# A change to a kernel

A Trainium2 kernel in raw Bass. Each change is traced through the code before it is run; then its result is given, and at the end why.

## The inputs

From the reference program:

~~~python
kernel_name = 'mk_xattn_ffn_d1_seqx_r4_f50d2b'
~~~

The reference program's inputs, by name, type and shape:

~~~text
x: float32 [8, 256, 512]
ctx_2048: float32 [8, 256, 512]
mask_Bx1x2048_fk1: float32 [8, 1, 512]
L0_xattn_Wq: float32 [256, 256]
L0_xattn_bq: float32 [256]
L0_xattn_Wk: float32 [256, 256]
L0_xattn_bk: float32 [256]
L0_xattn_Wv: float32 [256, 256]
L0_xattn_bv: float32 [256]
L0_ffn_gate_w: float32 [8, 512]
L0_ffn_w1: float32 [8, 704, 512]
L0_ffn_w2: float32 [8, 512, 352]
~~~

## The kernel

This version passes the check below. Parts that the changes do not touch are left out, as marked.

~~~python
from contextlib import ExitStack
import numpy as np
import concourse.bass as bass
from concourse import mybir
F32 = mybir.dt.float32
BF16 = mybir.dt.bfloat16
U32 = mybir.dt.uint32
I32 = mybir.dt.int32
ALU = mybir.AluOpType
ACT = mybir.ActivationFunctionType
X = mybir.AxisListType.X
B, C, T = 8, 256, 512
H, D = 16, 16
P = 128
UNITS = B * C // P
UH = P // D
NEG = 1.0e6
SCALE = 1.0 / float(np.sqrt(D))
EPS = 1e-5
E, I = 8, 352
# ... lines 21 to 26 left out
BIAS_ROW = D * len(PAIRS)
MAX_ROW = BIAS_ROW + 1
GROUP = 32
RAW_ROWS = BIAS_ROW + 1
ALL_ROWS = MAX_ROW + 3
# ... lines 32 to 34 left out
WRING = 3
ICHUNKS = [(0, 128), (128, 128), (256, 96)]
# ... lines 37 to 43 stand in the diff
    return 0 <= n < UNITS
def half(n):
    return n % 2
# ... lines 47 to 52 left out
class Count:
    def __init__(self, sem, events, step=1):
        self.sem, self.step, self.no = sem, step, {}
        if callable(events):
            events = [(n, name) for n in range(FIRST, LAST + 1) for name in events(n)]
        for event in events:
            self.no[event] = len(self.no) + 1
    def at(self, n, name, back=0):
        no = self.no.get((n, name))
        return None if no is None or no <= back else (no - back) * self.step
# ... lines 63 to 78 stand in the diff
        max_ = [(n, ("max", m)) for m in pairs_of(n, s)]
        ev += max_[:1]
        if s == 7 and has(n - 2):
            ev.append((n, "ranks"))
# ... lines 83 to 95 stand in the diff
    return [(s, j) for s in range(8) for j in range(4)] if has(n) else []
def build(nc, x, ctxt, mask, maskc, maskd, wq, wk, wv, bq, bk, bv, gate, w1, w2, ident, ut, iotas, out):
    top = ExitStack()
    with top:
        def dram(name, shape, dt):
            return nc.dram_tensor(name, shape, dt, kind="Internal").ap()
        stack_d = dram("stack_d", [2, 2, len(PAIRS), D, UH, T], BF16)
        mf_d = dram("mf_d", [2, T], F32)
        mrow_d = dram("mrow_d", [B, 2, 4, T], BF16)
        pv_d = dram("pv_d", [2, 2, 4, 32, T], F32)
        recip_d = dram("recip_d", [2, UH, T], F32)
# ... lines 107 to 111 left out
        idf = ksb("idf", [P, P], F32)
# ... lines 113 to 120 left out
        def load_expert(eng, e, chunk):
            at = (e % WRING) * WN
            if chunk < 4:
                o = at + chunk * 2 * I
                eng.dma_start(wring[:, o:o + 2 * I], w1[e, chunk * P:chunk * P + P, :]
# ... lines 126 to 135 left out
        experts(nc, load_expert, wring, weights_in, out, routed_d, idf, tab, ends, pairi)
def attention(nc, load_expert, x, ctxt, mask, maskc, maskd, wq, wk, wv, bq, bk, bv, gate, ident, ut, iotas,
              out, stack_d, mf_d, mrow_d, pv_d, recip_d, routed_d, idf, counts, io, tab, ends, pairi, pad):
    st = ExitStack()
    with st:
        def sb(name, shape, dt=F32):
            return st.enter_context(nc.sbuf_tensor(name, shape, dt))
        def sem(name):
            return st.enter_context(nc.semaphore(name))
        upper = sb("upper", [P, P], BF16)
# ... lines 146 to 161 left out
        qkf = sb("qkf", [P, 2, 2, T])
        rest = sb("rest", [P, 2, T])
        parts = sb("parts", [P, 2, 3, T], BF16)
        qk = [sb(f"qk{i}", [P, 2, UH, T], BF16) for i in range(2)]
        qs, ks = ([t[:, side] for t in qk] for side in range(2))
        vp = [sb(f"vp{i}", [P, 4, UH, 32]) for i in range(2)]
# ... lines 168 to 175 stand in the diff
        rb = sb("rb", [P, T])
        xr = sb("xr", [P, T])
# ... lines 178 to 190 left out
        vt = sb("vt", [P, 4, P])
        utf = sb("utf", [P, P])
        before = sb("before", [P, E], BF16)
        first = sb("first", [1, E], BF16)
        junk = sb("junk", [P, 2, E])
        f = sb("f", [P, 6, E])
# ... lines 197 to 203 stand in the diff
        posf = sb("posf", [P, 2])
        pos = sb("pos", [P, 2, 2], U32)
        tiles = [st.enter_context(nc.psum_tensor(f"tile{i}", [P, 2, T], F32)) for i in range(NSLOT)]
        sc = [st.enter_context(nc.psum_tensor(f"sc{i}", [P, T], F32)) for i in range(NSC)]
        pvb = st.enter_context(nc.psum_tensor("pvb", [P, T], F32))
# ... lines 209 to 212 left out
        const_loaded = sem("const_loaded")
        const_made = sem("const_made")
        mask_made = sem("mask_made")
        mf_kept = sem("mf_kept")
        qf_in = sem("qf_in")
# ... lines 218 to 221 left out
        def of(ahead, *names):
            return lambda n: list(names) if has(n + ahead) else []
        ready = Count(sem("tile_ready"), TILES)
        drained = Count(sem("tile_drained"), [t for t in TILES if t[1] != "xT"])
        xt_out = Count(sem("xt_out"), of(-2, "xT"))
        scored = Count(sem("scored"), step_events)
        exped = Count(sem("exped"), step_events)
        pved = Count(sem("pved"), of(0, *range(8)))
        pv_out = Count(sem("pv_out"), of(0, 0, 1))
        pv_kept = [Count(sem(f"pv_kept{g}"), of(0, "g"), 16) for g in range(2)]
        x_in = [Count(sem(f"x_in{h}"), lambda n, h=h: ["x"] if has(n + 5) and half(n + 5) == h else [], 16)
                for h in range(2)]
        ctx_in = Count(sem("ctx_in"), lambda n: ["c"] if half(n) and has(n + 3) else [], 32)
        stats = Count(sem("stats"), of(5, "s", "a"))
        rstd = Count(sem("rstd"), of(5, "eps", "pow"))
        normed = Count(sem("normed"), of(5, "n"))
        split = [Count(sem(f"split{side}"), of(3 - side, 0, 1, 2, 3)) for side in range(2)]
# ... lines 239 to 246 stand in the diff
        post_in = Count(sem("post_in"), of(-1, "p"), 32)
        rb_in = Count(sem("rb_in"), of(-1, "rb"), 16)
        post = Count(sem("post"), of(-1, "mul", "x1"))
        x1_kept = Count(sem("x1_kept"), of(-2, "x"), 16)
        stats2 = Count(sem("stats2"), of(-2, "s", "a"))
        rstd2 = Count(sem("rstd2"), of(-2, "eps", "pow"))
        normed2 = Count(sem("normed2"), of(-2, 0, 1))
        choice = Count(sem("choice"), of(-2, "v8", "i8", "i8f", "sel", "selb"))
        gate_exp = Count(sem("gate_exp"), of(-2, "e"))
        place = Count(sem("place"), of(-2, "p0", "pos"))
        summed = Count(sem("summed"), of(-3, "s"))
        counted = sem("counted")
        weight = Count(sem("weight"), of(-3, "t", "ex1", "w0", "w1"))
        routed = Count(sem("routed"), of(-3, 0, 1), 16)
# ... lines 261 to 267 left out
        const = ((idf[:, :], ident),
                 (wv_s[:, :, :], wv.rearrange("(c p) o -> p c o", p=P)),
                 (bv_s[:, :], bv.rearrange("(o c) -> o c", o=1).broadcast_to([P, C])),
                 (mc[:, :, :], maskc),
                 (utf[:, :], ut),
                 (gate_s[:, :, :], gate.rearrange("(c p) e -> p c e", p=P)),
                 (md[:, :, :], maskd))
        CONST = 16 * len(const)
        MADE = 6
# ... lines 277 to 284 stand in the diff
                w = u + 3
                rows_ = slice(batch(w) * C, batch(w) * C + C)
                if (due := ready.at(u - 1, "v")) is not None:
                    sp.wait_ge(ready.sem, due)
                if (due := drained.at(u - 3, "k")) is not None:
                    sp.wait_ge(drained.sem, due)
                sp.dma_start(cin[:, parity(w)], ctxt[rows_, :].rearrange("(c p) t -> p c t", p=P)
                             ).then_inc(ctx_in.sem, 16)
                sp.dma_start(mb[:, parity(w), :], mask[batch(w):batch(w) + 1, :].broadcast_to([P, T])
                             ).then_inc(ctx_in.sem, 16)
            def load_x(u):
                w = u + 5
                if (due := normed.at(u - 2, "n")) is not None:
                    sp.wait_ge(normed.sem, due)
                sp.dma_start(xin[:, half(w), :], x[rows(w), :]).then_inc(x_in[half(w)].sem, 16)
            def stack(w, g):
                if (due := scored.at(w - 2, (4 * g + 3, 3))) is not None:
                    sp.wait_ge(scored.sem, due)
                heads = slice(4 * g, 4 * g + 4)
                sp.dma_start(qk[half(w)][0:BIAS_ROW, :, heads, :],
                             stack_d[half(w), :, :, :, heads, :].rearrange("s i d h t -> (i d) s h t")
                             ).then_inc(stacked[g].sem, 16)
                sp.dma_start(qk[half(w)][BIAS_ROW:BIAS_ROW + 1, :, heads, :],
                             mrow_d[batch(w):batch(w) + 1]).then_inc(stacked[g].sem, 16)
            def keep_split(u, side):
                w = u + 3 - side
                if (due := stacked[1].at(w - 3, "g")) is not None:
                    sp.wait_ge(stacked[1].sem, due)
                sp.wait_ge(split[side].sem, split[side].at(u, 3))
                for first, n, part in RUNS:
                    if side == 0:
                        src = parts[:, 0, part:part + 1, :].broadcast_to([P, n, T])
                    else:
                        src = parts[:, 1, 0:n, :]
                    sp.dma_start(stack_d[half(w), side, first:first + n].rearrange("i d h t -> (d h) i t"), src
                                 ).then_inc(split_kept[side].sem, 16)
            def store_product(u, g):
                sp.wait_ge(pv_out.sem, pv_out.at(u, g))
                if (due := den_in.at(u - 1, "d")) is not None:
                    sp.wait_ge(den_in.sem, due)
                if (due := post_in.at(u - 1, "p")) is not None:
# ... lines 326 to 332 left out
            def load_product(u):
# ... lines 334 to 337 left out
                if (due := rec_made.at(u - 1, "r")) is not None:
                    sp.wait_ge(rec_made.sem, due)
                sp.dma_start(den[:, :], product[:, D, :].rearrange("h (j t) -> h j t", t=32)
                              ).then_inc(den_in.sem, 16)
                if (due := post.at(u - 1, "x1")) is not None:
                    sp.wait_ge(post.sem, due)
                sp.dma_start(num[:, :], product[:, 0:D, :]).then_inc(post_in.sem, 16)
# ... lines 345 to 349 left out
            def load_recip(u):
                sp.wait_ge(rec_kept.sem, rec_kept.at(u, "k"))
                if (due := post.at(u - 1, "mul")) is not None:
# ... lines 353 to 365 stand in the diff
                if u and has(u + 1):
                    stack(u + 1, 1)
                if half(u) and has(u + 3):
                    load_ctx(u)
                if has(u + 5):
                    load_x(u)
                for n in (2 * u - 2, 2 * u - 1):
                    if 0 <= n < WRING * CHUNKS:
# ... lines 374 to 387 stand in the diff
                    sp.wait_ge(split_kept[0].sem, split_kept[0].at(u - 1, "k"))
                    sp.wait_ge(split_kept[1].sem, split_kept[1].at(u, "k"))
# ... lines 390 to 392 left out
                if has(u - 1):
                    load_recip(u)
# ... lines 395 to 401 stand in the diff
                                 ).then_inc(padded, 16)
                sp.dma_start(out[TOKENS:TOKENS + P, :], pad[:, 0:T]).then_inc(padded, 16)
            load_x(-5)
            load_x(-4)
            load_ctx(-3)
            sp.wait_ge(mask_made, 2)
            sp.dma_start(mf_d[:, :], mf[:, :, :]).then_inc(mf_kept, 16)
# ... lines 409 to 418 stand in the diff
                             ).then_inc(mrow_kept, 16)
            keep_split(-3, 0)
            keep_split(-2, 1)
# ... lines 422 to 424 left out
            sp.wait_ge(split_kept[1].sem, split_kept[1].at(-2, "k"))
            stack(0, 0)
# ... lines 427 to 441 stand in the diff
                    sp.wait_ge(const_made, MADE)
# ... lines 443 to 452 left out
        def _(pool):
            def ones_of(h):
                pool.memset(ks[h][96:128, :, :], 1.0).then_inc(ones_made, 1)
                pool.wait_ge(ones_made, 2 * h + 1)
                pool.memset(vp[h][:, :, :, D:], 1.0).then_inc(ones_made, 1)
                pool.wait_ge(ones_made, 2 * h + 2)
            def values_out(u):
                w = u + 1
                pool.wait_ge(const_loaded, CONST)
                pool.wait_ge(drained.sem, drained.at(u, "v"))
                if (due := pved.at(u - 1, 7)) is not None:
                    pool.wait_ge(pved.sem, due)
                pool.tensor_tensor(vp[half(w)][:, :, :, 0:D],
                                   vt[:, :, :].rearrange("p c (h d) -> p c h d", d=D),
                                   mc[:, batch(w), :].rearrange("p (c a b) -> p c a b", a=1, b=1)
                                   .broadcast_to([P, 4, UH, D]), ALU.mult).then_inc(vmade.sem, 1)
            def scatter(u):
                v = u - 3
                pool.wait_ge(const_made, MADE)
                pool.wait_ge(ready.sem, ready.at(u - 1, "ranks"))
                pool.tensor_tensor(before[:, :], before[:, :], selb[:, :], ALU.add).then_inc(summed.sem, 1)
                pool.tensor_copy(xa[:, half(v), :, T + 1:T + 2],
                                 io[:, 80 + v:81 + v].rearrange("p (a o) -> p a o", a=1)
                                 .broadcast_to([P, 2, 1])).then_inc(weight.sem, 1)
# ... lines 477 to 493 left out
            def batch_rstd(u):
                at = ln[:, half(u + 5), :]
                pool.wait_ge(stats.sem, stats.at(u, "a"))
                pool.tensor_scalar(at[:, 9:10], at[:, 7:8], EPS, None, ALU.add).then_inc(rstd.sem, 1)
                pool.wait_ge(rstd.sem, rstd.at(u, "eps"))
                pool.tensor_tensor(at[:, 8:9], at[:, 9:10], io[:, 1:2], ALU.pow).then_inc(rstd.sem, 1)
# ... lines 500 to 504 left out
            def part(u, side):
                w = u + 3 - side
                src = qkf[:, half(w), side, :]
                done = split[side]
                at = u - side
                pool.wait_ge(drained.sem, drained.at(at, "qk"[side]))
                if (due := split_kept[side].at(u - 1, "k")) is not None:
# ... lines 512 to 522 left out
            def residual(u):
# ... lines 524 to 528 left out
                if (due := x1_kept.at(u - 1, "x")) is not None:
                    pool.wait_ge(x1_kept.sem, due)
                if (due := normed2.at(u - 1, 1)) is not None:
# ... lines 532 to 535 left out
            batch_rstd(-5)
            batch_rstd(-4)
# ... lines 538 to 553 stand in the diff
                    values_out(u)
                if has(u - 3):
                    scatter(u)
                if has(u + 5):
                    batch_rstd(u)
                if has(u + 3):
                    part(u, 0)
# ... lines 561 to 564 left out
        def _(act):
            def product_out(u, g):
                act.wait_ge(pved.sem, pved.at(u, 4 * g + 3))
                if (due := pv_kept[g].at(u - 1, "g")) is not None:
                    act.wait_ge(pv_kept[g].sem, due)
                nc.scalar.activation(ov[:, g, :], pvb[:, :], ACT.Copy).then_inc(pv_out.sem, 1)
            def transposed_out(u):
                act.wait_ge(ready.sem, ready.at(u, "xT"))
                if (due := drained.at(u - 1, "logits")) is not None:
                    act.wait_ge(drained.sem, due)
                nc.scalar.activation(xt[:, :, :], tiles[TILE_NO[u, "xT"] % NSLOT][:, 0, :]
                                     .rearrange("p (c o) -> p c o", c=4), ACT.Copy).then_inc(xt_out.sem, 1)
            def gate_weight(u):
                act.wait_ge(choice.sem, choice.at(u, "v8"))
                if (due := weight.at(u, "w1")) is not None:
# ... lines 580 to 582 left out
            def unit(u):
                for s in range(8):
                    for j in range(4):
                        if has(u):
                            act.wait_ge(scored.sem, scored.at(u, (s, j)))
                            if j == 0 and (due := pved.at(u, s, back=2)) is not None:
                                act.wait_ge(pved.sem, due)
                            nc.scalar.activation(pr[s % 2][:, j, :], sc[(32 * u + 4 * s + j) % NSC][:, :],
# ... lines 591 to 599 left out
            for dst, src, loaded in early:
# ... lines 601 to 607 stand in the diff
        @block.vector
        def _(dve):
            def batch_stats(u, step):
                w = u + 5
                if not has(w):
                    return
                at = ln[:, half(w), :]
                if step == 0:
                    dve.wait_ge(x_in[half(w)].sem, x_in[half(w)].at(u, "x"))
                    if (due := normed.at(u - 2, "n")) is not None:
                        dve.wait_ge(normed.sem, due)
                    dve.bn_stats(at[:, 0:6], xin[:, half(w), :]).then_inc(stats.sem, 1)
                if step == 1:
                    dve.wait_ge(stats.sem, stats.at(u, "s"))
                    dve.bn_aggr(at[:, 6:8], at[:, 0:6]).then_inc(stats.sem, 1)
            def normalize(u):
                w = u + 5
                if not has(w):
                    return
                at = ln[:, half(w), :]
                dve.wait_ge(rstd.sem, rstd.at(u, "pow"))
                if (due := ready.at(w - 7 + half(w + 1), "q")) is not None:
                    dve.wait_ge(ready.sem, due)
                dve.tensor_scalar(xh[:, parity(w), half(w), :], xin[:, half(w), :], at[:, 6:7], at[:, 8:9],
                                  ALU.subtract, ALU.mult).then_inc(normed.sem, 1)
            def token_normalize(u, j):
                v = u - 2
                if not has(v):
                    return
                dve.wait_ge(rstd2.sem, rstd2.at(u, "pow"))
                if j == 0 and (due := routed.at(u - 1, 1)) is not None:
                    dve.wait_ge(routed.sem, due)
                dve.tensor_scalar(xa[:, half(v), j, 0:T], x1[:, half(v), :], l2[:, 6:7], l2[:, 8:9],
                                  ALU.subtract, ALU.mult).then_inc(normed2.sem, 1)
            def token_stats(u, step):
                v = u - 2
                if not has(v):
                    return
                if step == 0:
                    dve.wait_ge(post.sem, post.at(u - 1, "x1"))
                    if (due := normed2.at(u - 1, 1)) is not None:
                        dve.wait_ge(normed2.sem, due)
                    dve.bn_stats(l2[:, 0:6], x1[:, half(v), :]).then_inc(stats2.sem, 1)
                if step == 1:
                    dve.wait_ge(stats2.sem, stats2.at(u, "s"))
                    dve.bn_aggr(l2[:, 6:8], l2[:, 0:6]).then_inc(stats2.sem, 1)
            def reciprocals(u, step):
# ... lines 655 to 659 left out
                if step == 1:
                    dve.wait_ge(rec_made.sem, rec_made.at(u, "r"))
                    if (due := rec_kept.at(u - 1, "k")) is not None:
# ... lines 663 to 665 left out
            def tile_of(u, name):
                dve.wait_ge(ready.sem, ready.at(u, name))
                return tiles[TILE_NO[u, name] % NSLOT]
            def maximum(u, j):
# ... lines 670 to 696 stand in the diff
                    return
                if step == 0:
                    dve.tensor_copy(lg[:, :], tile_of(u, "logits")[:, 0, 0:E]).then_inc(drained.sem, 1)
                if step == 1:
                    dve.wait_ge(drained.sem, drained.at(u, "logits"))
                    if (due := gate_exp.at(u - 1, "e")) is not None:
# ... lines 703 to 710 left out
                if step == 4:
                    dve.wait_ge(choice.sem, choice.at(u, "i8f"))
                    dve.tensor_tensor(sel[:, :, :], io[:, 8:16].rearrange("p (a e) -> p a e", a=1)
                                      .broadcast_to([P, 2, E]),
                                      i8f[:, 0:2].rearrange("p (j o) -> p j o", o=1).broadcast_to([P, 2, E]),
                                      ALU.is_equal).then_inc(choice.sem, 1)
                if step == 5:
                    dve.wait_ge(choice.sem, choice.at(u, "sel"))
                    if (due := summed.at(u, "s")) is not None:
                        dve.wait_ge(summed.sem, due)
                    dve.tensor_tensor(selb[:, :], sel[:, 0, :], sel[:, 1, :], ALU.add).then_inc(choice.sem, 1)
            def rows_of(u, step):
# ... lines 723 to 725 left out
                if step == 0:
                    t = tile_of(u, "ranks")
                    for j in range(2):
                        dve.scalar_tensor_tensor(out=junk[:, j, :], in0=sel[:, j, :], scalar=1.0,
                                                 in1=t[:, 0, 0:E], op0=ALU.mult, op1=ALU.mult,
                                                 accum_out=posf[:, j:j + 1]
                                                 ).then_inc((place, drained)[j].sem, 1)
                if step == 1:
                    dve.wait_ge(place.sem, place.at(u, "p0"))
                    dve.wait_ge(drained.sem, drained.at(u, "ranks"))
                    if (due := routed.at(u - 1, 1)) is not None:
                        dve.wait_ge(routed.sem, due)
                    dve.tensor_copy(pos[:, half(v), :], posf[:, :]).then_inc(place.sem, 1)
            def projection_out(u, side):
                w = u + 3
                if not has(w):
                    return
                t = tile_of(u, "qk"[side])
                dve.wait_ge(ctx_in.sem, ctx_in.at(w - 3 - half(w), "c"))
                if (due := split[side].at(u - 2 + side, 1)) is not None:
                    dve.wait_ge(split[side].sem, due)
                dve.scalar_tensor_tensor(
                    out=qkf[:, half(w), side, :], in0=t[:, 0, :],
                    scalar=bqk[:, side, half(w):half(w) + 1], in1=mb[:, parity(w), :],
                    op0=ALU.add, op1=ALU.mult).then_inc(drained.sem, 1)
            def values_out(u):
                w = u + 1
                if not has(w):
                    return
                t = tile_of(u, "v")
                if (due := vmade.at(u - 1, "v")) is not None:
                    dve.wait_ge(vmade.sem, due)
                dve.tensor_tensor(vt[:, :, :], t[:, 0, :].rearrange("p (c o) -> p c o", c=4),
# ... lines 759 to 803 stand in the diff
                at_ = [0]
# ... lines 805 to 820 left out
                num_n = io[0:1, 32:32 + NT].rearrange("p (n o) -> p n o", o=1).broadcast_to(nt_e)
# ... lines 822 to 825 left out
                do(dve.tensor_tensor(g0, g2, f[0:1, CUM:CUM + 1, :].broadcast_to(nt_e), ALU.is_ge))
                do(dve.tensor_tensor(g1, g0, f[0:1, SEG:SEG + 1, :].broadcast_to(nt_e), ALU.mult))
# ... lines 828 to 844 left out
            def key_parts(u):
                w = u + 2
                src = qkf[:, half(w), 1, :]
                dve.wait_ge(drained.sem, drained.at(u - 1, "k"))
# ... lines 849 to 858 left out
            dve.memset(pad[:, 0:T + 1], 0.0).then_inc(const_made, 1)
            dve.memset(ones[:, :], 1.0).then_inc(const_made, 1)
            dve.memset(before[:, :], 0.0).then_inc(const_made, 1)
            for u in (-5, -4):
                batch_stats(u, 0)
                batch_stats(u, 1)
            normalize(-5)
            normalize(-4)
            dve.wait_ge(io_in, 16)
            dve.tensor_copy(first[:, :], io[0:1, 16:24]).then_inc(const_made, 1)
            dve.tensor_scalar(pad[:, T + 1:T + 2], io[:, 0:1], float(TOKENS), None, ALU.add
                              ).then_inc(const_made, 1)
# ... lines 871 to 875 left out
            projection_out(-3, 0)
            dve.wait_ge(wk_in, 32)
            projection_out(-3, 1)
            dve.tensor_copy(mrow[:, 0, :], mall[:, :]).then_inc(mask_made, 1)
            dve.tensor_scalar(mrow[:, 1, :], mall[:, :], 1.0, NEG / SCALE, ALU.subtract, ALU.mult
                              ).then_inc(mask_made, 1)
# ... lines 882 to 910 stand in the diff
            dve.tensor_copy(counts[:, :], tiles[0][:, 0, 0:E]).then_inc(counted, 1)
# ... lines 912 to 914 left out
        def _(pe):
            def slot(u, name):
                i = TILE_NO[u, name]
                if i >= NSLOT:
                    last = TILES[i - NSLOT]
                    if last[1] == "xT":
                        pe.wait_ge(xt_out.sem, xt_out.at(*last))
                    else:
                        pe.wait_ge(drained.sem, drained.at(*last))
                return tiles[i % NSLOT]
            def scores(u, s, j):
                g, c = s // 4, s % 4
                h = 4 * g + j
# ... lines 928 to 934 stand in the diff
                                 ks[half(u)][0:ALL_ROWS, h, c * P:c * P + P],
                                 qs[half(u)][0:ALL_ROWS, h, :], start=True, stop=True
                                 ).then_inc(scored.sem, 1)
# ... lines 938 to 944 stand in the diff
                    last = nc.tensor.matmul(t[:, i, :], qs[half(w)][0:RAW_ROWS, h, c * P:c * P + P],
                                            ks[half(w)][0:RAW_ROWS, h, :], start=True, stop=True)
# ... lines 947 to 958 stand in the diff
                if s == 0:
                    pe.wait_ge(vmade.sem, vmade.at(u - 1, "v"))
                    if (due := pv_out.at(u - 1, 1)) is not None:
# ... lines 962 to 965 left out
                for i in range(4):
                    last = nc.tensor.matmul(pvb[32 * i:32 * i + 32, :], vp[half(u)][:, c, 4 * g + i, :],
                                            pr[s % 2][:, i, :], start=(c == 0), stop=(c == 3))
                last.then_inc(pved.sem, 1)
            def project(u, side):
                w = u + 3
                if not has(w):
                    return
                t = slot(u, "qk"[side])
                if side == 0:
                    pe.wait_ge(normed.sem, normed.at(w - 4 - half(w), "n"))
                else:
                    pe.wait_ge(ctx_in.sem, ctx_in.at(w - 3 - half(w), "c"))
                weight, source = ((wq_s, xh), (wk_s, cin))[side]
                for c in range(2):
                    last = nc.tensor.matmul(t[:, 0, :], weight[:, c, half(w) * P:half(w) * P + P],
                                            source[:, parity(w), c, :], start=(c == 0), stop=(c == 1))
                last.then_inc(ready.sem, 1)
            def values(u):
                w = u + 1
                if not has(w):
                    return
                t = slot(u, "v")
                for s in range(4):
                    for c in range(2):
                        last = nc.tensor.matmul(t[:, 0, s * P:s * P + P],
                                                cin[:, parity(w), c, s * P:s * P + P],
                                                wv_s[:, c, half(w) * P:half(w) * P + P],
                                                start=(c == 0), stop=(c == 1))
                last.then_inc(ready.sem, 1)
            def transpose_tokens(u):
# ... lines 997 to 999 left out
                t = slot(u, "xT")
                for c in range(4):
                    last = nc.tensor.transpose(t[:, 0, c * P:c * P + P],
                                               xa[:, half(u), 0, c * P:c * P + P], idf[:, :])
                last.then_inc(ready.sem, 1)
            def logits(u):
# ... lines 1006 to 1008 left out
                t = slot(u, "logits")
                for c in range(4):
                    last = nc.tensor.matmul(t[:, 0, 0:E], xt[:, c, :], gate_s[:, c, :],
                                            start=(c == 0), stop=(c == 3))
                last.then_inc(ready.sem, 1)
            def ranks(u):
# ... lines 1015 to 1017 left out
                t = slot(u, "ranks")
                if (due := summed.at(u, "s")) is not None:
                    pe.wait_ge(summed.sem, due)
                nc.tensor.matmul(t[:, 0, 0:E], ones[0:1, :], first[:, :], start=True, stop=False)
# ... lines 1022 to 1033 stand in the diff
                    if has(u):
                        scores(u, s, 0)
                        scores(u, s, 1)
                    for m in todo[:1]:
                        raw_scores(u, m)
# ... lines 1039 to 1045 left out
                    if s == 7:
                        ranks(u)
# ... lines 1048 to 1056 stand in the diff
                        project(u, 0)
                    if s == 4:
                        transpose_tokens(u)
# ... lines 1060 to 1066 stand in the diff
            project(-3, 0)
            pe.wait_ge(wk_in, 32)
# ... lines 1069 to 1088 stand in the diff
            pe.wait_ge(drained.sem, drained.total())
            nc.tensor.matmul(tiles[0][:, 0, 0:E], ones[:, :], before[:, :], start=True, stop=True).then_inc(counted, 1)
def experts(nc, load_expert, wring, weights_in, out, routed_d, idf, tab, ends, pairi):
    st = ExitStack()
    with st:
        def sb(name, shape, dt=F32):
            return st.enter_context(nc.sbuf_tensor(name, shape, dt))
        def sem(name):
            return st.enter_context(nc.semaphore(name))
# ... lines 1098 to 1101 left out
        at = sb("at", [P, len(ICHUNKS), P])
# ... lines 1103 to 1149 left out
        def _(dve):
# ... lines 1151 to 1195 left out
            last = last_tile(dve)
# ... lines 1197 to 1232 left out
        def _(pe):
            count = pairs(pe)
            def transpose_rows(n, k):
# ... lines 1236 to 1238 left out
                for c in range(4):
                    last = nc.tensor.transpose(xtp[:, c * P:c * P + P], xl[:, k, c * P:c * P + P], idf[:, :])
                last.then_inc(xt_ready, 1)
            def project(k, off, dst, o, done):
                for c in range(4):
                    last = nc.tensor.matmul(dst[:, 0:I], xt[k][:, c, :],
                                            wring[:, bass.ds(off + (c * 2 * I + o), I)],
                                            start=(c == 0), stop=(c == 3))
                last.then_inc(done, 1)
# ... lines 1248 to 1256 left out
            def transpose_act(n, k):
# ... lines 1258 to 1260 left out
                for c, (o, w) in enumerate(ICHUNKS):
                    last = nc.tensor.transpose(atp[0:w, c * P:c * P + P], ac[:, k, o:o + w], idf[:, :])
                last.then_inc(at_ready, 1)
            def down(n, k):
# ... lines 1265 to 1268 left out
                for c, (o, w) in enumerate(ICHUNKS):
                    last = nc.tensor.matmul(dp[:, :], at[0:w, c, :], wring[0:w, bass.ds(off + (W1N + c * T), T)],
                                            start=(c == 0), stop=(c == len(ICHUNKS) - 1))
                last.then_inc(down_done, 1)
# ... lines 1273 to 1284 left out
            last = last_tile(pe)
# ... lines 1286 to 1325 left out
~~~

## The check

Each version is built for the chip and then run in the instruction-level simulator with its race detector on. The run must end, and the outputs must be finite and agree with the reference within bounds. A version can fail by a data race, a semaphore race, a deadlock, NaN or inf, wrong values, a read of memory that it has not written, or a refusal by the build. The simulator fills memory that was never written with NaN and refuses most reads of bytes that still belong to an earlier tile.

## Change 1, to the kernel above

~~~diff
--- before.py
+++ after.py
@@ -37,7 +37,7 @@
 FIRST, LAST = -5, UNITS + 2
 CHUNKS = 6
 NPAIR = 16
-LEAD = 4
+LAG = 4
 NSLOT = 2
 NSC = 3
 def has(n):
@@ -63,16 +63,16 @@
     def total(self):
         return self.step * len(self.no)
 def pairs_of(n, s):
-    first = LEAD + 2 * s
-    if first < NPAIR:
-        return [first, first + 1] if has(n + 1) else []
-    return [first - NPAIR, first - NPAIR + 1] if has(n + 2) else []
+    first = 2 * s - LAG
+    if first < 0:
+        return [first + NPAIR, first + NPAIR + 1] if has(n) else []
+    return [first, first + 1] if has(n + 1) else []
 def unit_of(n, m):
-    return n + 1 if m >= LEAD else n + 2
+    return n if m >= NPAIR - LAG else n + 1
 def fillers(n, s):
     return ((["v"] if s == 1 and has(n + 1) else []) + (["q"] if s == 3 and has(n + 3) else [])
             + (["xT"] if s == 4 and has(n - 2) else []) + (["logits"] if s == 5 and has(n - 2) else [])
-            + (["maxT"] if s == 6 and has(n + 1) else []) + (["k"] if s == 7 and has(n + 3) else []))
+            + ([("maxT", 1)] if s == 2 and has(n) else []) + ([("maxT", 0)] if s == 6 and has(n + 1) else []) + (["k"] if s == 7 and has(n + 3) else []))
 def tile_events(n):
     ev = []
     for s in range(8):
@@ -83,13 +83,12 @@
         ev += max_[1:]
         ev += [(n, name) for name in fillers(n, s)]
         if n == 0 and s == 0:
+            ev.append((-1, "k"))
+        if n == 0 and s == 2:
             ev.append((-1, "q"))
-        if n == 0 and s == 2:
-            ev.append((-1, "k"))
     return ev
-FIRST_TILES = ([(-3, "q"), (-3, "k"), (-2, "q"), (-2, "k")] + [(-2, ("max", m)) for m in range(LEAD)]
-               + [(-1, ("max", m)) for m in range(LEAD, NPAIR)] + [(-1, "maxT"), (-1, ("max", 0)), (-1, ("max", 1)),
-               (-1, "v"), (-1, ("max", 2)), (-1, ("max", 3))])
+FIRST_TILES = ([(-3, "q"), (-3, "k"), (-2, "q"), (-2, "k")] + [(-1, ("max", m)) for m in range(8)]
+               + [(-1, "v"), (-1, ("maxT", 0))] + [(-1, ("max", m)) for m in range(8, NPAIR - LAG)])
 TILES = FIRST_TILES + [tile for n in range(LAST + 1) for tile in tile_events(n)]
 TILE_NO = {tile: i for i, tile in enumerate(TILES)}
 def step_events(n):
@@ -168,8 +167,8 @@
         pr = [sb(f"pr{i}", [P, 4, T]) for i in range(2)]
         ov = sb("ov", [P, 2, T])
         mx = sb("mx", [P, 2, 32])
-        mxr = sb("mxr", [32, P])
-        mxt = sb("mxt", [32, 3, P], BF16)
+        mxr = sb("mxr", [16, P])
+        mxt = sb("mxt", [16, 3, P], BF16)
         den = sb("den", [P, 32])
         rec = sb("rec", [P, 2, 32])
         num = sb("num", [P, T])
@@ -197,7 +196,7 @@
         fi = sb("fi", [P, 2, E], I32)
         padrow = sb("padrow", [1, E], I32)
         ge = sb("ge", [1, 3, NT * E])
-        qf = pr[0][:, :, :].rearrange("p (g s) t -> p g s t", g=2)
+        qf = pr[0][:, 0:2, :]
         mf = ge[:, :, :].rearrange("o a b -> o (a b)")[:, 0:2 * T].rearrange("o (s t) -> o s t", s=2)
         tf = sb("tf", [1, 8, NT])
         pairf = sb("pairf", [1, 2])
@@ -239,8 +238,8 @@
         split_kept = [Count(sem(f"split_kept{side}"), of(3 - side, "k"), 3 * 16) for side in range(2)]
         stacked = [Count(sem(f"stacked{g}"), of(2 - g, "g"), 32) for g in range(2)]
         vmade = Count(sem("vmade"), of(1, "v"))
-        maxsplit = Count(sem("maxsplit"), of(1, "p0", "p1", "p2"))
-        maxrows = Count(sem("maxrows"), of(1, "m"), 48)
+        maxsplit = Count(sem("maxsplit"), lambda n: [(g, i) for g in (1, 0) if has(n + 1 - g) for i in range(3)])
+        maxrows = Count(sem("maxrows"), lambda n: [g for g in (1, 0) if has(n + 1 - g)], 48)
         den_in = Count(sem("den_in"), of(-1, "d"), 16)
         rec_made = Count(sem("rec_made"), of(-1, "r", "m"))
         rec_kept = Count(sem("rec_kept"), of(-1, "k"), 16)
@@ -277,8 +276,8 @@
         def heads_in(eng, heads):
             eng.wait_ge(drained.sem, drained.at(-3, "k"))
             for h in heads:
-                at = GROUP * (h % 4)
-                eng.dma_start(qf[at:at + D, h // 4, :, :], qkf[h::UH, 0, :, :]).then_inc(qf_in, 16)
+                at = GROUP * h
+                eng.dma_start(qf[at:at + D, :, :], qkf[h::UH, 0, :, :]).then_inc(qf_in, 16)
         @block.sync
         def _(sp):
             def load_ctx(u):
@@ -353,13 +352,13 @@
                     sp.wait_ge(post.sem, due)
                 sp.dma_start(rb[:, :], recip_d[half(u - 1)].rearrange("h (o t) -> h o t", o=1)
                               .broadcast_to([UH, D, T])).then_inc(rb_in.sem, 16)
-            def keep_maxima(u):
-                w = u + 1
-                sp.wait_ge(maxsplit.sem, maxsplit.at(u, "p2"))
-                if (due := scored.at(u - 1, (7, 3))) is not None:
+            def keep_maxima(u, g):
+                w = u + 1 - g
+                sp.wait_ge(maxsplit.sem, maxsplit.at(u, (g, 2)))
+                if (due := scored.at(w - 2, (4 * g + 3, 3))) is not None:
                     sp.wait_ge(scored.sem, due)
                 for i in range(3):
-                    sp.dma_start(qs[half(w)][MAX_ROW + i:MAX_ROW + i + 1, :, :]
+                    sp.dma_start(qs[half(w)][MAX_ROW + i:MAX_ROW + i + 1, 4 * g:4 * g + 4, :]
                                  .rearrange("o h (c t) -> o (h c) t", t=P), mxt[:, i, :]
                                  ).then_inc(maxrows.sem, 16)
             def unit(u):
@@ -374,14 +373,17 @@
                         load_expert(sp, n // CHUNKS, n % CHUNKS)
                 if has(u - 1):
                     store_product(u - 1, 1)
-                if u == 0:
-                    keep_split(-1, 0)
                 if has(u + 2):
                     keep_split(u, 1)
+                if u == 0:
+                    keep_maxima(0, 1)
+                    keep_split(-1, 0)
                 if has(u - 1):
                     load_product(u)
                 if has(u - 2):
                     store_x1(u)
+                if u and has(u):
+                    keep_maxima(u, 1)
                 if has(u - 1):
                     store_recip(u)
                 if has(u + 2):
@@ -395,7 +397,7 @@
                 if has(u + 3):
                     keep_split(u, 0)
                 if has(u + 1):
-                    keep_maxima(u)
+                    keep_maxima(u, 0)
             def pads():
                 for i in range(4):
                     sp.dma_start(routed_d[E * CAP + i * P:E * CAP + (i + 1) * P, :], pad[:, :]
@@ -409,10 +411,9 @@
             load_x(-3)
             load_x(-2)
             sp.wait_ge(mf_kept, 16)
-            for g in range(2):
-                sp.dma_start(qf[D::GROUP, g, :, :], mf_d.rearrange("(o s) t -> o s t", o=1).broadcast_to([4, 2, T])
-                             ).then_inc(qf_in, 16)
-            heads_in(sp, range(4))
+            sp.dma_start(qf[D::GROUP, :, :], mf_d.rearrange("(o s) t -> o s t", o=1).broadcast_to([4, 2, T])
+                         ).then_inc(qf_in, 16)
+            heads_in(sp, range(2))
             sp.wait_ge(mask_made, 4)
             for side in range(2):
                 sp.dma_start(mrow_d[:, side], mrow[:, side:side + 1, :].broadcast_to([B, 4, T])
@@ -427,15 +428,15 @@
             stack(0, 1)
             keep_split(-2, 0)
             load_ctx(-1)
-            load_x(-1)
             keep_split(-1, 1)
+            keep_maxima(-1, 0)
             sp.wait_ge(ones_made, 3)
             sp.wait_ge(split_kept[0].sem, split_kept[0].at(-2, "k"))
             sp.wait_ge(split_kept[1].sem, split_kept[1].at(-1, "k"))
             for g in range(2):
                 sp.wait_ge(stacked[g].sem, stacked[g].at(g - 2, "g"))
                 stack(1, g)
-            keep_maxima(-1)
+            load_x(-1)
             for u in range(LAST + 1):
                 unit(u)
                 if u == 1:
@@ -538,16 +539,17 @@
             pool.wait_ge(normed.sem, normed.at(-4, "n"))
             ones_of(1)
             part(-3, 0)
-            batch_rstd(-3)
-            batch_rstd(-2)
             part(-2, 0)
             part(-1, 1)
             values_out(-1)
-            batch_rstd(-1)
-            part(-1, 0)
+            batch_rstd(-3)
+            batch_rstd(-2)
             for u in range(LAST + 1):
                 if has(u + 2):
                     part(u, 1)
+                if u == 0:
+                    part(-1, 0)
+                    batch_rstd(-1)
                 if has(u - 2):
                     token_rstd(u)
                 if has(u + 1):
@@ -601,7 +603,7 @@
                 act.dma_start(dst, src).then_inc(loaded, 16)
             for dst, src in const:
                 act.dma_start(dst, src).then_inc(const_loaded, 16)
-            heads_in(act, range(4, 8))
+            heads_in(act, range(2, 4))
             act.wait_ge(const_made, MADE)
             for u in range(FIRST, LAST + 1):
                 unit(u)
@@ -670,27 +672,28 @@
                 w = unit_of(u, j)
                 if not has(w):
                     return
-                if j == 0 and (due := ready.at(u - 1, "maxT")) is not None:
+                if j == 0 and (due := ready.at(u - 1, ("maxT", 1))) is not None:
                     dve.wait_ge(ready.sem, due)
                 t = tile_of(u, ("max", j))
                 cols = mx[:, half(w), 2 * j:2 * j + 2]
-                if w == 0:
-                    at = 4 * (4 * (j // 8) + 2 - 2 * (j % 2)) + j % 8 // 2
+                if w == 0 and j < 8:
+                    at = 4 * (2 - 2 * (j % 2)) + j // 2
                     cols = mx[:, 0, at:at + 5:4]
                 dve.tensor_reduce(cols, t[:, :, :], X, ALU.max, negate=True
                                   ).then_inc(drained.sem, 1)
-            def split_maxima(u):
-                if not has(u + 1):
-                    return
-                t = tile_of(u, "maxT")[0:32, 0, 0:P]
-                if (due := maxrows.at(u - 1, "m")) is not None:
+            def split_maxima(u, g):
+                w = u + 1 - g
+                if not has(w):
+                    return
+                t = tile_of(u, ("maxT", g))[0:16, 0, 0:P]
+                if (due := maxrows.at(u - g, 1 - g)) is not None:
                     dve.wait_ge(maxrows.sem, due)
                 dve.tensor_copy(mxt[:, 0, :], t).then_inc(maxsplit.sem, 1)
-                dve.wait_ge(maxsplit.sem, maxsplit.at(u, "p0"))
+                dve.wait_ge(maxsplit.sem, maxsplit.at(u, (g, 0)))
                 dve.tensor_tensor(mxr[:, :], t, mxt[:, 0, :], ALU.subtract).then_inc(drained.sem, 1)
-                dve.wait_ge(drained.sem, drained.at(u, "maxT"))
+                dve.wait_ge(drained.sem, drained.at(u, ("maxT", g)))
                 dve.tensor_copy(mxt[:, 1, :], mxr[:, :]).then_inc(maxsplit.sem, 1)
-                dve.wait_ge(maxsplit.sem, maxsplit.at(u, "p1"))
+                dve.wait_ge(maxsplit.sem, maxsplit.at(u, (g, 1)))
                 dve.tensor_tensor(mxt[:, 2, :], mxr[:, :], mxt[:, 1, :], ALU.subtract).then_inc(maxsplit.sem, 1)
             def choose(u, step):
                 if not has(u - 2):
@@ -759,45 +762,49 @@
                                   bv_s[:, half(w) * P:half(w) * P + P].rearrange("p (a o) -> p a o", a=1)
                                   .broadcast_to([P, 4, P]), ALU.add).then_inc(drained.sem, 1)
             def unit(u):
-                maximum(u, 4)
-                maximum(u, 5)
+                maximum(u, 12)
+                maximum(u, 13)
+                if u == 0:
+                    projection_out(-1, 1)
+                    batch_stats(-1, 0)
+                    batch_stats(-1, 1)
+                maximum(u, 14)
+                token_stats(u, 0)
+                maximum(u, 15)
+                token_stats(u, 1)
+                values_out(u)
+                maximum(u, 0)
+                token_normalize(u, 0)
+                maximum(u, 1)
+                token_normalize(u, 1)
+                split_maxima(u, 1)
                 if u == 0:
                     projection_out(-1, 0)
-                maximum(u, 6)
-                token_stats(u, 0)
-                maximum(u, 7)
-                token_stats(u, 1)
-                values_out(u)
-                maximum(u, 8)
-                token_normalize(u, 0)
-                maximum(u, 9)
-                token_normalize(u, 1)
-                if u == 0:
-                    projection_out(-1, 1)
-                maximum(u, 10)
+                    normalize(-1)
+                maximum(u, 2)
                 batch_stats(u, 0)
                 reciprocals(u, 0)
-                maximum(u, 11)
+                maximum(u, 3)
                 batch_stats(u, 1)
                 reciprocals(u, 1)
                 projection_out(u, 0)
-                maximum(u, 12)
-                maximum(u, 13)
-                maximum(u, 14)
+                maximum(u, 4)
+                maximum(u, 5)
+                maximum(u, 6)
                 normalize(u)
-                maximum(u, 15)
+                maximum(u, 7)
                 choose(u, 0)
                 choose(u, 1)
                 choose(u, 2)
                 choose(u, 3)
-                maximum(u, 0)
+                maximum(u, 8)
                 choose(u, 4)
-                maximum(u, 1)
+                maximum(u, 9)
                 choose(u, 5)
-                split_maxima(u)
-                maximum(u, 2)
+                split_maxima(u, 0)
+                maximum(u, 10)
                 rows_of(u, 0)
-                maximum(u, 3)
+                maximum(u, 11)
                 rows_of(u, 1)
                 projection_out(u, 1)
             def plan_tiles():
@@ -882,29 +889,22 @@
             key_parts(-2)
             projection_out(-2, 0)
             projection_out(-2, 1)
-            for j in range(LEAD):
-                maximum(-2, j)
+            for j in range(4):
+                maximum(-1, j)
+            dve.wait_ge(const_loaded, CONST)
+            dve.tensor_copy(upper[:, :], utf[:, :]).then_inc(const_made, 1)
+            dve.wait_ge(const_made, MADE)
+            for j in range(4, 8):
+                maximum(-1, j)
+            values_out(-1)
+            split_maxima(-1, 0)
+            for j in range(8, NPAIR - LAG):
+                maximum(-1, j)
             for u in (-3, -2):
                 batch_stats(u, 0)
                 batch_stats(u, 1)
-            dve.wait_ge(const_loaded, CONST)
-            dve.tensor_copy(upper[:, :], utf[:, :]).then_inc(const_made, 1)
-            dve.wait_ge(const_made, MADE)
-            for j in range(LEAD, 8):
-                maximum(-1, j)
             normalize(-3)
             normalize(-2)
-            for j in range(8, NPAIR):
-                maximum(-1, j)
-            split_maxima(-1)
-            maximum(-1, 0)
-            maximum(-1, 1)
-            values_out(-1)
-            maximum(-1, 2)
-            maximum(-1, 3)
-            batch_stats(-1, 0)
-            batch_stats(-1, 1)
-            normalize(-1)
             for u in range(LAST + 1):
                 unit(u)
             dve.wait_ge(counted, 1)
@@ -928,7 +928,9 @@
                 if u == 0 and c == 0 and j == 0:
                     pe.wait_ge(stacked[g].sem, stacked[g].at(g - 2, "g"))
                 if s == 0 and j == 0:
-                    pe.wait_ge(maxrows.sem, maxrows.at(u - 1, "m"))
+                    pe.wait_ge(maxrows.sem, maxrows.at(u - 1, 0))
+                if s == 4 and j == 0:
+                    pe.wait_ge(maxrows.sem, maxrows.at(u, 1))
                 if (due := exped.at(u, (s, j), back=NSC)) is not None:
                     pe.wait_ge(exped.sem, due)
                 nc.tensor.matmul(sc[(32 * u + 4 * s + j) % NSC][:, :],
@@ -938,7 +940,7 @@
             def raw_scores(u, m):
                 w = unit_of(u, m)
                 if m % 8 == 0:
-                    pe.wait_ge(stacked[m // 8].sem, stacked[m // 8].at(u, "g"))
+                    pe.wait_ge(stacked[m // 8].sem, stacked[m // 8].at(w - 2 + m // 8, "g"))
                 t = slot(u, ("max", m))
                 for i in range(2):
                     h, c = (2 * m + i) // 4, (2 * m + i) % 4
@@ -947,12 +949,11 @@
                 last.then_inc(ready.sem, 1)
             def first_raw(u, m):
                 t = slot(u, ("max", m))
-                g, c, j = m // 8, m % 8 // 2, 2 - 2 * (m % 2)
+                c, j = m // 2, 2 - 2 * (m % 2)
                 for i in range(2):
                     at = GROUP * (j + i)
-                    both = qf[at:at + D + 1, g, :, :]
-                    last = nc.tensor.matmul(t[:, i, :], both[:, 0, c * P:c * P + P], both[:, 1, :],
-                                            start=True, stop=True)
+                    last = nc.tensor.matmul(t[:, i, :], qf[at:at + D + 1, 0, c * P:c * P + P],
+                                            qf[at:at + D + 1, 1, :], start=True, stop=True)
                 last.then_inc(ready.sem, 1)
             def product(u, s):
                 g, c = s // 4, s % 4
@@ -1022,12 +1023,14 @@
                 nc.tensor.matmul(t[:, 0, 0:E], upper[:, :], selb[:, :], start=False, stop=False)
                 nc.tensor.matmul(t[:, 0, 0:E], ones[:, :], before[:, :], start=False, stop=True
                                  ).then_inc(ready.sem, 1)
-            def transpose_maxima(u):
-                if not has(u + 1):
-                    return
-                pe.wait_ge(drained.sem, drained.at(u, ("max", NPAIR - 1)))
-                t = slot(u, "maxT")
-                nc.tensor.transpose(t[0:32, 0, 0:P], mx[:, half(u + 1), :], idf[:, :]).then_inc(ready.sem, 1)
+            def transpose_maxima(u, g):
+                w = u + 1 - g
+                if not has(w):
+                    return
+                pe.wait_ge(drained.sem, drained.at(u, ("max", 8 * g + 7)))
+                t = slot(u, ("maxT", g))
+                nc.tensor.transpose(t[0:16, 0, 0:P], mx[:, half(w), 16 * g:16 * g + 16], idf[:, :]
+                                    ).then_inc(ready.sem, 1)
             def unit(u):
                 for s in range(8):
                     todo = pairs_of(u, s)
@@ -1048,9 +1051,11 @@
                     for m in todo[1:]:
                         raw_scores(u, m)
                     if u == 0 and s == 0:
+                        project(-1, 1)
+                    if s == 2:
+                        transpose_maxima(u, 1)
+                    if u == 0 and s == 2:
                         project(-1, 0)
-                    if u == 0 and s == 2:
-                        project(-1, 1)
                     if s == 1:
                         values(u)
                     if s == 3:
@@ -1060,7 +1065,7 @@
                     if s == 5:
                         logits(u)
                     if s == 6:
-                        transpose_maxima(u)
+                        transpose_maxima(u, 0)
                     if s == 7:
                         project(u, 1)
             pe.wait_ge(wq_in, 32)
@@ -1069,20 +1074,16 @@
             project(-3, 1)
             project(-2, 0)
             project(-2, 1)
-            pe.wait_ge(qf_in, 10 * 16)
-            for m in range(LEAD):
-                first_raw(-2, m)
-            for m in range(LEAD, NPAIR):
+            pe.wait_ge(qf_in, 5 * 16)
+            for m in range(8):
                 first_raw(-1, m)
             pe.wait_ge(const_loaded, CONST)
+            values(-1)
             pe.wait_ge(const_made, MADE)
             pe.wait_ge(ones_made, 4)
-            transpose_maxima(-1)
-            raw_scores(-1, 0)
-            raw_scores(-1, 1)
-            values(-1)
-            raw_scores(-1, 2)
-            raw_scores(-1, 3)
+            transpose_maxima(-1, 0)
+            for m in range(8, NPAIR - LAG):
+                raw_scores(-1, m)
             for u in range(LAST + 1):
                 unit(u)
             pe.wait_ge(summed.sem, summed.total())
~~~

### Trace

1. Hunks in diff order.
 - `LEAD=4` becomes `LAG=4`.
 - `pairs_of`, `unit_of`, `fillers`, `tile_events` and `FIRST_TILES` get a new tile order. "maxT" becomes ("maxT",1) at s=2 and ("maxT",0) at s=6.
 - `mxr` and `mxt` shrink to 16 partitions. `qf` becomes `pr[0][:, 0:2, :]`.
 - `maxsplit` and `maxrows` get events per half g.
 - `heads_in` covers heads 0-3, and `qf_in` totals 5.
 - `keep_maxima(u,g)` runs twice a unit on SP. `load_x(-1)` and `keep_split(-1,0)` move.
 - Pool: `part(-1,0)` and `batch_rstd` move.
 - Vector: `maximum` columns, `split_maxima(u,g)`, unit order and prelude.
 - PE: maxrows waits, the stacked wait, `first_raw`, `transpose_maxima(u,g)`, unit and prelude.

2. Tile order. UNITS=16, LAST=18.
 - Prelude TILES: -3q, -3k, -2q, -2k, max0..7, v, maxT0, max8..11. PE issues project x4, `first_raw` 0..7, `values(-1)`, `transpose_maxima(-1, 0)`, `raw_scores` 8..11. Vector drains max 0..3, 4..7, `values_out(-1)`, `split_maxima(-1, 0)`, 8..11. All three agree.
 - Unit 0: s0 is 12,13,(-1,k); s1 is 14,15,v; s2 is 0,1,maxT1,(-1,q); s3 is 2,3,q; s4 is 4,5; s5 is 6,7; s6 is 8,9,maxT0; s7 is 10,11,k.
 - PE matches: `project(-1, 1)` at s0, then transpose 1 before `project(-1, 0)` at s2. Vector matches: `projection_out(-1, 1)` after 13, `split_maxima(u, 1)` after 1, `projection_out(-1, 0)` next.
 - Middle unit: xT at s4, logits after 7, maxT0 after 9, ranks between 10 and 11. Vector has `choose(u, 0)` after 7, split 0 after 9, `rows_of(u, 0)` between 10 and 11.
 - Unit 15: `has(15)` gives 12..15 and maxT1; `has(16)` is false, so 0..11 and maxT0 vanish in both `unit_of` and `pairs_of`. Unit 16 has no maxima. The counts hold.

3. Do the maxima land in the right columns? `first_raw` m: c=m//2, heads j and j+1 with j=2-2*(m%2). Wanted columns 4h+c are 4j+c and 4j+c+4. `at = 4 * (2 - 2 * (j % 2)) + j // 2`, `at:at+5:4` gives those. m=7 gives j=0, c=3, columns 3 and 7; m=6 gives 11 and 15. Pairs 0..7 fill 0..15, exactly what transpose g=0 reads. Pairs 8..15 of unit 0 use 2j, 2j+1, and `raw_scores` has 2m+i=4h+c. Values agree.

4. Are the `qf` bytes all present? Heads 0..3 go to partitions 32h..32h+15 with [16,2,T] on both sides. The mask rows are 16,48,80,112. Increments: 1 (mask) + 2 (SP) + 2 (Activation) = 5, and PE waits `5 * 16`. K=17 operands start at 0/32/64/96. The pair of different row tiles writes `t[:, i, :]`, two different banks, and a slot is reused only after its drain. The alias with `pr[0]`: the first exp waits on scored(0,(0,0)), later in PE order; the Trainium skill (TensorE) says matmuls complete in program order. Closed.

5. Is `mx` overwritten before its transposes read it? Unit u, j=0 writes half(u+1) after `ready.at(u - 1, ("maxT", 1))`, the last reader of unit u-1's maxima. Pairs 12..15 of unit u write half(u), last read by maxT1 of u-2; that wait was made in unit u-1 at j=0. At u=-1 and 0 it is None and both halves are fresh. PE reads after `drained.at(u, ("max", 8 * g + 7))`; for g=1, pairs 8..11 drained a unit earlier under smaller counts.

6. Single `mxt`/`mxr`, two uses per unit. Counts of `maxrows`: (-1,0)=48, (0,1)=96, (0,0)=144, (1,1)=192. Vector waits `maxrows.at(u - g, 1 - g)`: u=0,g=1 takes (-1,0)=48; u=0,g=0 takes (0,1)=96; u=1,g=1 takes (0,0)=144. Each is the preceding batch. Can increments of two batches mix under one wait? SP issues batch (0,1) only after maxsplit (0,(1,2)), produced after Vector saw 48. So each full multiple is complete first, as the DMA page requires for a shared semaphore. `mxr` is safe through the same chain. `maxsplit` order (-1: g0), (0: g1, g0) matches the calls.

7. Query rows MAX_ROW.. . `keep_maxima(u,g)` writes heads 4g..4g+3 of `qs[half(w)]`, last read by scores of w-2 up to s=4g+3; it waits `scored.at(w - 2, (4 * g + 3, 3))`. Scores wait (u-1,0) at s=0 and (u,1) at s=4, the halves whose heads they read. Raw scores read only RAW_ROWS=MAX_ROW rows, so never these. Shapes: destination [1,16,128] with h and c mergeable, source [16,128]. Fine.

8. Raw scores and stacking. m=0, w=u+1: `stacked[0].at(u-1)`, which is `stack(u+1,0)`. m=8: `stacked[1].at(u)`, `stack(u+1,1)`; at u=-1 that is (-1), `stack(0,1)`. Now pairs 12..15 of unit u read heads 6,7 of `qk[half(u)]` in unit u, s 0-1. Overwriter `stack(u+2,1)` waits scored(u,(7,3)), later on PE. `stack(u+2,0)` touches heads 0..3, whose raw reads ended in unit u-1.

9. Prelude deadlock? PE needs qf_in, const_loaded, const_made=6, ones_made=4. Vector's sixth const_made follows max 3 and needs only const_loaded, which Activation issues before `heads_in`. SP `keep_maxima(-1, 0)` waits for split 0, which needs no later SP item: `stack(0,1)` for pair 8 was issued before it, and `load_x(-1)` is wanted only in unit 0. `load_x(-1)` waits normed(-3), needing Pool `batch_rstd(-3)` after `values_out(-1)`, which needs drained v. No cycle.

10. Unit 0. Vector `batch_stats(-1, 0)` needs `load_x(-1)`, issued. `normalize(-1)` needs Pool `batch_rstd(-1)`, behind `part(0,1)` (drained (-1,k), already done) and `part(-1,0)` (drained (-1,q), the preceding Vector item). SP: `keep_split(0,1)`, `keep_maxima(0,1)`, then `keep_split(-1,0)`; split 1 on Vector precedes the drain of (-1,q) that part(-1,0) needs. Stats, rstd and normed keep order -3,-2,-1,0. `projection_out(-1,1)` overwrites `qkf` half 0, read by `heads_in`; those DMAs ended before PE passed 5*16, seen through ready. `normalize(-1)` writes xh for w=4 after ready(-2,q); `project(-1,0)` takes normed(-2), done in the prelude.

11. Steady deadlock: PE at s=4 now waits for SP `keep_maxima(u,1)`. SP items before it: `store_product(u-1,1)` needs pv_out(u-1,1), which product(u,0) also waits for, and exp of s=2 waits for pved(u,0), so it is met before s=4. `keep_split(u,1)` needs drained(u-1,k). `load_product(u)`'s visible waits are on u-1. Some lines of it and of `store_x1` are left out; x1 for that unit is post(u-1), used by `token_stats(u, 0)`. `stack(u+2,0)`, which needs scored(u,(3,3)), comes later. Vector before split 1 waits rstd2(u) and routed(u-1), Pool work whose printed waits stay at u-1 or early u. No cycle shows.

12. New operands: transpose reads `mx[:, half(w), 16g:16g+16]` [128,16] F32 into partitions 0..15 of PSUM, with a 128x128 identity. Vector reads one PSUM input at partition 0. `cin`/`mb` reuse: `load_ctx(3)` waits drained(0,k), after (-1,q) and (-1,k), so swapping q and k is harmless. Legal and ordered.

13. Weighing: no fault was met. The riskiest access is the reuse of the single `mxt` by two splits a unit, closed by `maxrows.at(u - g, 1 - g)`; next is the s=4 wait against SP order, closed by placing `keep_maxima(u, 1)` before `store_product(u, 0)`. The remaining doubt lies in unprinted waits. The forecast is a pass.

Verdict before the run: it passes the check (chance of passing: 90 in 100).

### Result

The version passed the check. It also gave the right result on a Trainium2 chip.

## Why change 1 passed

A near version read memory that it had not written, or went out of bounds:

~~~text
RuntimeError: Attempt to read data for sbuf tensor vt (id: 62) accessed memory that's uninitialized
~~~

From that version to this one:

~~~diff
--- before.py
+++ after.py
@@ -687,5 +687,5 @@
                     return
                 t = tile_of(u, ("maxT", g))[0:16, 0, 0:P]
-                if (due := maxrows.at(u - 1 + g, 1 - g)) is not None:
+                if (due := maxrows.at(u - g, 1 - g)) is not None:
                     dve.wait_ge(maxrows.sem, due)
                 dve.tensor_copy(mxt[:, 0, :], t).then_inc(maxsplit.sem, 1)
@@ -897,6 +897,6 @@
             for j in range(4, 8):
                 maximum(-1, j)
+            values_out(-1)
             split_maxima(-1, 0)
-            values_out(-1)
             for j in range(8, NPAIR - LAG):
                 maximum(-1, j)
~~~

The risk lies in counted semaphores: `drained` and `ready` number events by their order in `TILES` (`drained` skips `xT`), so each engine must drain or fill tiles in that list's order. The code decides this, through `Count` and `FIRST_TILES`.

In the prelude the list runs four projections, `max` 0 to 7, `(-1, "v")`, `(-1, ("maxT", 0))`. `drained` must therefore reach 13 for the values tile and 14 for the transposed maxima. PE issues `values(-1)` before `transpose_maxima(-1, 0)`, and Vector runs `values_out(-1)` before `split_maxima(-1, 0)`, so 13 means that `vt` is written.

The near version called `split_maxima(-1, 0)` first. Its `dve.tensor_tensor(mxr[:, :], t, mxt[:, 0, :], ALU.subtract).then_inc(drained.sem, 1)` supplied the thirteenth increment. Pool's `pool.wait_ge(drained.sem, drained.at(u, "v"))` passed, and its multiply read `vt`, which nothing had written: the message names exactly that tensor. Vector itself would next have waited for 14 ahead of its own `values_out(-1)`, which points to a hang behind the first error (not run).

The other differing line is a separate fault that the message does not report. With `maxrows.at(u - 1 + g, 1 - g)`, the split for u=0, g=1 waits for `(0, 0)`, count 144, which only a later split can lead to, and the split for u=0, g=0 gets None and does not wait at all. The passing line waits for 48 and 96 there, as step 6 of the trace counts.

The printed unit orders agree on PE, Vector and `TILES` as well, including unit 0's exchange of `(-1, "k")` and `(-1, "q")`. The pass and the chip's right result fit this.

The trace in hindsight. The forecast was right. Step 2 decided it: it set the PE and Vector sequences against `TILES` and found `values_out(-1)` before `split_maxima(-1, 0)`, the order that the near version broke. It did not say what a swap would do, namely that a count meant for `v` is met by another tile's drain.

Step 11 rested partly on left-out lines of `load_product` and `store_x1`, and step 12 on the unprinted `parity`. The pass settles the open doubt about a cycle between the s=4 `maxrows` wait and the SP queue for this program.

To carry over. When a change reorders tiles whose semaphore thresholds come from one event list, compare that list with each engine's actual order, prelude included. A swapped pair lets another tile's increment satisfy a consumer's wait.
